# A change to a kernel

A Trainium2 kernel in raw Bass. Each change is traced through the code before it is run; then its result is given, and at the end why.

## The inputs

The reference program's inputs, by name, type and shape:

~~~text
x: float32 [4, 256, 256]
ctx_512: float32 [4, 256, 64]
g_xattn: float32 [1]
g_ffn: float32 [1]
L0_xattn_W0: float32 [8, 64, 32]
L0_xattn_a_self0: float32 [8, 32]
L0_xattn_a_neigh0: float32 [8, 32]
L0_xattn_b0: float32 [8, 32]
L0_xattn_W1: float32 [8, 256, 32]
L0_xattn_a_self1: float32 [8, 32]
L0_xattn_a_neigh1: float32 [8, 32]
L0_xattn_b1: float32 [8, 32]
L0_ffn_w_router: float32 [8, 256]
L0_ffn_wg: float32 [8, 640, 256]
L0_ffn_wu: float32 [8, 640, 256]
L0_ffn_wd: float32 [8, 256, 640]
L0_ffn_sg: float32 [2, 640, 256]
L0_ffn_su: float32 [2, 640, 256]
L0_ffn_sd: float32 [2, 256, 640]
~~~

## The kernel

This version passes the check below. Parts that the changes do not touch are left out, as marked.

~~~python
from contextlib import ExitStack
import concourse.bass as bass
from concourse import mybir
F32 = mybir.dt.float32
BF16 = mybir.dt.bfloat16
U32 = mybir.dt.uint32
I32 = mybir.dt.int32
ALU = mybir.AluOpType
ACT = mybir.ActivationFunctionType
AX = mybir.AxisListType
P = 128
B, N, D = 4, 256, 256
F_IN = 64
HEADS, FO = 8, 32
E, NSH, I = 8, 2, 640
T = B * N
HV = N // P
TT = T // P
KC = D // P
IC = I // P
TOPK = 2
SLOT_TILES = TOPK * TT + E - 1
REGION = T + P
REGIONS = E + 1
ROW = D + 8
W_COL, ID_COL = D, D + 1
QUAD = 4
UNITS = HV * HEADS // QUAD
LAYERS = 2
LEAK = 0.2
MASK = 1e10
EPS = 1e-5
BIG = 3.0e38
GU = 2 * I
W_EXP = KC * GU + IC * D
GATE_CHUNKS = ((0, 256), (256, 256), (512, 128))
PARTS = 3
SIDES = 2
PART_ROWS = 32 * PARTS
RAMPS = 12
PIECES = NSH * IC
DOWNS = ((0, 0), (0, 1), (1, 0), (1, 1))
SLOTS_IN = 6
PEELED = 4
ROUTED_LOOPS = (SLOT_TILES - 1 - PEELED) // SLOTS_IN
N_PARAMS = 2 * LAYERS * D + LAYERS * D + 2
PAIR = 2
STREAM = LAYERS * B
ALL_UNITS = STREAM * UNITS
FILL_AT = ALL_UNITS - 8
AHEAD = 3
def gate_col(i):
    c0, cw = GATE_CHUNKS[i * P // 256]
    return 2 * c0 + i * P - c0, 2 * c0 + cw + i * P - c0
def build(nc, x, ctx_t, w0, w1, params, w_router, w_experts, slots, out):
    with ExitStack() as stack:
        def sb(name, shape, dt=F32):
            return stack.enter_context(nc.sbuf_tensor(name, shape, dt))[(slice(None),) * len(shape)]
        def bank(name, shape, dt=F32):
            return stack.enter_context(nc.psum_tensor(name, shape, dt))[(slice(None),) * len(shape)]
        def sem(name):
            return stack.enter_context(nc.semaphore(name))
# ... lines 63 to 80 left out
        LATE = 4
        scratch_at = [(E - LATE) * W_EXP]
        def carve(shape, dt=F32):
            n = 1
            for s in shape[1:]:
                n *= s
            n = n if dt == F32 else (n + 1) // 2
            a = scratch_at[0]
            scratch_at[0] = a + n
# ... lines 90 to 95 left out
            return v
        x_in = [carve([P, HV, D]) if n < PAIR else sb(f"x_in{n}", [P, HV, D]) for n in range(B)]
        spare_in = tile_in.rearrange("p s r -> p (s r)")
        spare_t = tile_t.rearrange("p s k n -> p (s k n)")
# ... lines 100 to 125 left out
        ps_y = ps_pt.rearrange("p (h c d) -> p h c d", h=HV, c=PAIR)
        ps_f = bank("ps_f", [P, 512])
        ps_t = bank("ps_t", [P, 512])
        ps_o = bank("ps_o", [P, 512])
        ps_gu = bank("ps_gu", [P, 512])
        ps_chunk = (ps_gu, ps_z[:, 0, :], ps_z[:, 1, :])
# ... lines 132 to 140 left out
        dve_passed, pool_passed = sem("dve_passed"), sem("pool_passed")
        node_scores, feat_ready, feat_copied, parts_ready = sem("node_scores"), sem("feat_ready"), sem("feat_copied"), sem("parts_ready")
        z_ready, z_copied, bent_ready, max_ready = sem("z_ready"), sem("z_copied"), sem("bent_ready"), sem("max_ready")
        probs_ready, probs_turned = sem("probs_ready"), sem("probs_turned")
        probs_copied = sem("probs_copied")
        o_ready, o_read, att_ready, exp_ready = sem("o_ready"), sem("o_read"), sem("att_ready"), sem("exp_ready")
        h0_ready, h0_turned, h0_copied = sem("h0_ready"), sem("h0_turned"), sem("h0_copied")
        x_norm_ready, x_norm_turned, x_norm_copied = sem("x_norm_ready"), sem("x_norm_turned"), sem("x_norm_copied")
        rows_copied, router_ready, router_exped = sem("rows_copied"), sem("router_ready"), sem("router_exped")
        both_ready, ranks_ready, sent_ready, st_rows = sem("both_ready"), sem("ranks_ready"), sem("sent_ready"), sem("st_rows")
        gu_ready, tanh_ready, silu_ready, hid_ready = sem("gu_ready"), sem("tanh_ready"), sem("silu_ready"), sem("hid_ready")
        y_ready, y_saved, st_base = sem("y_ready"), sem("y_saved"), sem("st_base")
# ... lines 153 to 165 left out
        before = sb("before", [P, HV * E])
# ... lines 167 to 189 left out
        def _(sp):
            def load_ctx(n):
                sp.dma_start(ctx_sb[n % PAIR][0:F_IN, :], ctx_t[n]).then_inc(ld_ctx[n % PAIR], 16)
            def load_x(n):
                sp.dma_start(x_in[n], x[n * N:(n + 1) * N, :].rearrange("(h p) d -> p h d", p=P)).then_inc(ld_x[n], 16)
# ... lines 195 to 216 left out
            def load_tile(j, slot):
                row = sp.value_load(row_i[0:1, bass.ds(j, 1)], min_val=0, max_val=REGION * REGIONS - P)
                sp.dma_start(tile_in[:, slot, :], slots[bass.ds(row, P), :]).then_inc(r_ld[slot], 16)
            for j in range(SLOTS_IN):
                load_tile(j, j)
            FULL = SLOT_TILES // SLOTS_IN - 1
# ... lines 223 to 232 left out
        def _(pool):
# ... lines 234 to 265 left out
            def power(nth, c):
                pool.wait_ge(var_ready, nth + 1)
                pool.tensor_tensor(stats[c][:, :, 7:8], stats[c][:, :, 7:8], minus_half.rearrange("p (a o) -> p a o", o=1),
                                   ALU.pow).then_inc(inv_ready, 1)
            def copy_rows(n, c):
                pool.wait_ge(x_norm_ready, HV * n + HV)
                pool.sem_inc(pool_passed, 1)
                pool.tensor_copy(rows[c][1][:, :, 0:D], rows[c][0][:, :, 0:D]).then_inc(rows_copied, 1)
            def send_rows(n, c):
                pool.wait_ge(sent_ready, n + 1)
                pool.sem_inc(pool_passed, 1)
                for k in range(TOPK):
                    for half in range(HV):
                        pool.indirect_dma_start(
                            out=slots, out_offset=bass.IndirectOffsetOnAxis(ap=pos[:, c, k, half:half + 1], axis=0),
                            in_=rows[c][k][:, half, :], in_offset=None).then_inc(st_rows, 16)
# ... lines 282 to 292 left out
            def add_tile(j, slot, y_slot):
                pool.wait_ge(r_ysb, j + 1)
                pool.sem_inc(pool_passed, 1)
                pool.indirect_dma_start(
                    out=out, out_offset=bass.IndirectOffsetOnAxis(ap=tile_in[:, slot, ID_COL:ID_COL + 1].bitcast(U32), axis=0),
                    in_=y_sb[:, y_slot, :], in_offset=None, compute_op=ALU.add).then_inc(r_add, 16)
                pool.wait_ge(r_add, 16 * (j + 1))
# ... lines 300 to 305 left out
        def _(pe):
            def features(L):
                n = L % B
                if L < B:
                    pe.wait_ge(ld_ctx[n % PAIR], 16 * (n // PAIR + 1))
                    v = ctx_sb[n % PAIR]
                    src = [(v[0:F_IN, :], w0_sb[0:F_IN, :], wa_sb[0:F_IN, 0, :])]
                else:
                    pe.wait_ge(wa_ready, 2)
                    pe.wait_ge(ld_w1, 16)
                    pe.wait_ge(h0_copied, n + 1)
                    src = [(h0_t[n][:, k, :], w1_sb[:, k, :], wa_sb[:, 1 + k, :]) for k in range(KC)]
                for k, (v, w, wa) in enumerate(src):
                    mm = pe.matmul(ps_t[0:PART_ROWS, 0:N], wa, v, start=(k == 0), stop=(k == len(src) - 1))
                mm.then_inc(node_scores, 1)
                if L > 0:
                    pe.wait_ge(feat_copied, L)
                if L == STREAM - 1:
                    pe.wait_ge(router_exped, 1)
                for half in range(HV):
                    for k, (v, w, wa) in enumerate(src):
                        mm = pe.matmul(ps_f[:, half * D:(half + 1) * D], v[:, half * P:(half + 1) * P], w,
                                       start=(k == 0), stop=(k == len(src) - 1))
                mm.then_inc(feat_ready, 1)
            def scores(w):
                L, u = w // UNITS, w % UNITS
                half, quad = u // 2, u % 2
                v = parts_t[L % PAIR]
                if u == 0:
                    pe.wait_ge(parts_ready, L + 1)
                if w > 0:
                    pe.wait_ge(z_copied, w)
                for pair in range(QUAD // 2):
                    h = quad * QUAD + 2 * pair
                    pe.matmul(ps_z[:, pair, :], v[0:PART_ROWS, half * P:(half + 1) * P],
                              pick_self[0:PART_ROWS, h:h + 2, :], start=True, stop=False, skip_group_check=True)
                    for i in range(2):
                        mm = pe.matmul(ps_z[:, pair, i * N:(i + 1) * N], pick_neigh[0:PART_ROWS, h + i, :],
                                       v[0:PART_ROWS, :], start=False, stop=True, skip_group_check=True)
                mm.then_inc(z_ready, 1)
            def turn(w):
                pe.wait_ge(probs_ready, w + 1)
                if w > 0:
                    pe.wait_ge(probs_copied, w)
                for i in range(QUAD * HV):
                    mm = pe.transpose(ps_pt[:, i * P:(i + 1) * P], logits[:, w % AHEAD, i * P:(i + 1) * P], ident)
                mm.then_inc(probs_turned, 1)
            def weigh(w):
                L, u = w // UNITS, w % UNITS
                half, quad = u // 2, u % 2
                if u == 0:
                    pe.wait_ge(feat_copied, L + 1)
                    if L > 0:
                        pe.wait_ge(o_read, L)
                pe.wait_ge(probs_copied, w + 1)
                for i in range(QUAD):
                    h = quad * QUAD + i
                    for m in range(HV):
                        mm = pe.matmul(ps_o[:, half * D + h * FO:half * D + (h + 1) * FO],
                                       probs_t[:, w % 2, (i * HV + m) * P:(i * HV + m + 1) * P],
                                       feat[L % PAIR][:, m, h * FO:(h + 1) * FO],
                                       start=(m == 0), stop=(m == HV - 1))
                if u == UNITS - 1:
                    mm.then_inc(o_ready, 1)
            def turn_rows(src, done):
                for half in range(HV):
                    for k in range(KC):
                        mm = pe.transpose(ps_t[:, (k * HV + half) * P:(k * HV + half + 1) * P],
                                          src[:, half, k * P:(k + 1) * P], ident)
                mm.then_inc(done, 1)
            def turn_h0(n):
                pe.wait_ge(h0_ready, n + 1)
                turn_rows(elu[n % PAIR], h0_turned)
            def turn_x_norm(n):
                pe.wait_ge(x_norm_ready, HV * (n + 1))
                turn_rows(rows[n % PAIR][0], x_norm_turned)
            def router(n):
                pe.wait_ge(x_norm_copied, n + 1)
                if n > 0:
                    pe.wait_ge(router_exped, n)
                for half in range(HV):
                    for k in range(KC):
                        mm = pe.matmul(ps_f[:, half * E:(half + 1) * E], x_norm_t[n % PAIR][:, k, half * P:(half + 1) * P],
                                       router_w[:, k, :], start=(k == 0), stop=(k == KC - 1))
                mm.then_inc(router_ready, 1)
            def ranks(n, dst):
                pe.wait_ge(both_ready, n + 1)
                first, second = both_bf[:, 0:E], both_bf[:, E:2 * E]
                pe.matmul(dst[:, 0:E], below, first, start=True, stop=True)
                pe.matmul(dst[:, E:2 * E], below, second, start=True, stop=False)
                pe.matmul(dst[:, E:2 * E], ones_bf, first, start=False, stop=True)
                pe.matmul(dst[:, 2 * E:3 * E], ones_bf, first, start=True, stop=False)
                pe.matmul(dst[:, 2 * E:3 * E], ones_bf, second, start=False, stop=True).then_inc(ranks_ready, 1)
            def gate_up(n, i, dst):
                base = (E + i // IC) * W_EXP
                for part, col in enumerate(gate_col(i % IC)):
                    for k in range(KC):
                        a = base + k * GU + col
                        mm = pe.matmul(dst[:, part * N:(part + 1) * N], weights[:, a:a + P],
                                       x_norm_t[n % PAIR][:, k, :], start=(k == 0), stop=(k == KC - 1))
                mm.then_inc(gu_ready, 1)
            def down(n, half, e, dst):
                for i in range(IC):
                    a = (E + e) * W_EXP + KC * GU + i * D
                    mm = pe.matmul(dst, hid_shared[:, e, i, half * P:(half + 1) * P], weights[:, a:a + D],
                                   start=(e == 0 and i == 0), stop=(e == NSH - 1 and i == IC - 1))
                if half == HV - 1 and e == NSH - 1:
                    mm.then_inc(y_ready, 1)
            def filler(piece):
                if piece < 0 or piece >= PIECES + len(DOWNS):
                    return
                if piece == 0:
                    pe.wait_ge(x_norm_copied, 1)
                if piece < PIECES:
                    if piece > 0:
                        pe.wait_ge(hid_ready, piece)
                    gate_up(0, piece, ps_gu)
                else:
                    half, e = DOWNS[piece - PIECES]
                    if piece == PIECES:
                        pe.wait_ge(hid_ready, PIECES)
                    down(0, half, e, ps_gu[:, half * D:(half + 1) * D])
            pe.wait_ge(ident_ready, 1)
            pe.wait_ge(ld_w, 32)
            pe.wait_ge(wa_ready, 1)
            pe.wait_ge(pick_ready, 2)
            features(0)
            scores(0)
            features(1)
            scores(1)
            for w in range(ALL_UNITS):
                L, u = w // UNITS, w % UNITS
                if w == FILL_AT:
                    pe.wait_ge(ld_shared, 16)
                if w + 2 < ALL_UNITS:
                    scores(w + 2)
                turn(w)
                if u == 1 and 1 <= L < STREAM - 1:
                    features(L + 1)
                if u == 3 and 1 <= L <= B:
                    turn_h0(L - 1)
                if w == FILL_AT:
                    router(0)
                filler(2 * (w - FILL_AT))
                if w > 0:
                    weigh(w - 1)
                if u == 3 and L > B and L - B - 1 < PAIR:
                    turn_x_norm(L - B - 1)
                filler(2 * (w - FILL_AT) + 1)
                if w == FILL_AT + 3:
                    pe.wait_ge(feat_copied, STREAM)
                    ranks(0, ps_f)
                if w == FILL_AT + 6:
                    pe.wait_ge(sent_ready, 1)
                    router(1)
            for n in range(1, B):
                for i in range(PIECES):
                    m = PIECES * (n - 1) + i
                    if m == 0:
                        pe.wait_ge(y_saved, 1)
                    if m == 1:
                        pe.wait_ge(z_copied, ALL_UNITS)
                    if m >= 3:
                        pe.wait_ge(hid_ready, PIECES * n + i - 2)
                    gate_up(n, i, ps_chunk[m % 3])
                    if m == 0:
                        weigh(ALL_UNITS - 1)
                    if i == 6:
                        if n == 1:
                            pe.wait_ge(o_read, STREAM)
                        ranks(n, ps_o)
                if n + 1 < B:
                    turn_x_norm(n + 1)
                for e in range(NSH):
                    pe.wait_ge(hid_ready, PIECES * n + IC * (e + 1))
                    if n > 1 and e == 0:
                        pe.wait_ge(y_saved, n)
                    for half in range(HV):
                        down(n, half, e, ps_y[:, half, n % PAIR, :])
                    if n + 1 < B and e == 0:
                        router(n + 1)
            for e in range(E):
                pe.wait_ge(ld_expert[e], 16)
            def turn_in(q, r):
                j = SLOTS_IN * q + r
                pe.wait_ge(r_ld[r % SLOTS_IN], 16 * (q + r // SLOTS_IN + 1))
                if not isinstance(j, int) or j >= 1:
                    pe.wait_ge(r_xtc, j)
                for k in range(KC):
                    mm = pe.transpose(ps_t[:, k * P:(k + 1) * P], tile_in[:, r % SLOTS_IN, k * P:(k + 1) * P], ident)
                mm.then_inc(r_xt, 1)
            def gate_chunk(q, r, c, off):
                j = SLOTS_IN * q + r
                c0, cw = GATE_CHUNKS[c]
                if c == 0:
                    pe.wait_ge(r_xtc, j + 1)
                if not isinstance(j, int) or j >= 1:
                    pe.wait_ge(r_hid, 3 * j + c - 2)
                for k in range(KC):
                    mm = pe.matmul(ps_chunk[c][:, 0:2 * cw], tile_t[:, r % 2, k, :],
                                   weights[:, bass.ds(off + (k * GU + 2 * c0), 2 * cw)],
                                   start=(k == 0), stop=(k == KC - 1))
                mm.then_inc(r_gu, 1)
            def expert_at(q, r):
                e = pe.value_load(expert_i[0:1, bass.ds(SLOTS_IN * q + r, 1)], min_val=0, max_val=E - 1)
                return e * W_EXP
            def turn_hidden(q, r):
                j = SLOTS_IN * q + r
                pe.wait_ge(r_hid, 3 * j + 3)
                if not isinstance(j, int) or j >= 1:
                    pe.wait_ge(r_htc, j)
                for i in range(IC):
                    mm = pe.transpose(ps_pt[:, i * P:(i + 1) * P], hid[:, r % 2, i * P:(i + 1) * P], ident)
                mm.then_inc(r_ht, 1)
            def down_tile(q, r):
                j = SLOTS_IN * q + r
                off = expert_at(q, r)
                pe.wait_ge(r_htc, j + 1)
                if not isinstance(j, int) or j >= 1:
                    pe.wait_ge(r_ysb, j)
                for i in range(IC):
                    mm = pe.matmul(ps_o[:, 0:D], hid_t[:, r % 2, i, :],
                                   weights[:, bass.ds(off + (KC * GU + i * D), D)], start=(i == 0), stop=(i == IC - 1))
                mm.then_inc(r_y, 1)
            def step(q, r):
                s = SLOTS_IN * q + r
                inner = not isinstance(s, int)
                off = expert_at(q, r) if inner or s < SLOT_TILES else None
                if off is not None:
                    gate_chunk(q, r, 0, off)
                if inner or s >= 2:
                    down_tile(q, r - 2)
                if off is not None:
                    gate_chunk(q, r, 1, off)
                    gate_chunk(q, r, 2, off)
                if inner or s + 1 < SLOT_TILES:
                    turn_in(q, r + 1)
                if inner or 1 <= s <= SLOT_TILES:
                    turn_hidden(q, r - 1)
            pe.wait_ge(table_ready, 1)
            pe.wait_ge(y_saved, B)
            turn_in(0, 0)
            for s in range(PEELED):
                step(0, s)
            with pe.Fori(0, ROUTED_LOOPS) as q:
                for r in range(PEELED, PEELED + SLOTS_IN):
                    step(q, r)
            for s in range(PEELED + SLOTS_IN * ROUTED_LOOPS, SLOT_TILES + 2):
                step(0, s)
        @block.scalar
        def _(act):
            act.dma_start(w0_sb[0:F_IN, :], w0).then_inc(ld_w, 16)
            act.dma_start(w1_sb, w1.rearrange("(k p) n -> p k n", p=P)).then_inc(ld_w1, 16)
            act.dma_start(router_w, w_router.rearrange("(k p) e -> p k e", p=P)).then_inc(ld_w, 16)
            act.wait_ge(ld_params, 16)
            act.activation(tanh_gates, gates, ACT.Tanh).then_inc(gates_ready, 1)
            act.wait_ge(pick8_ready, SIDES * PARTS)
            act.activation(pick_self, pick8[:, 0, :].rearrange("p (h o) -> p h o", o=1).to_broadcast([P, HEADS, N]),
                           ACT.Copy).then_inc(pick_ready, 1)
            act.activation(pick_neigh, pick8[:, 1, :].rearrange("p (h o) -> p h o", o=1).to_broadcast([P, HEADS, P]),
                           ACT.Copy).then_inc(pick_ready, 1)
            def copy_features(L):
                act.wait_ge(feat_ready, L + 1)
                act.activation(feat[L % PAIR].rearrange("p a d -> p (a d)"), ps_f, ACT.Copy).then_inc(feat_copied, 1)
            def copy_scores(w):
                act.wait_ge(z_ready, w + 1)
                act.activation(logits[:, w % AHEAD, :], ps_z.rearrange("p a n -> p (a n)"), ACT.Copy).then_inc(z_copied, 1)
            def exponent(w):
                L, u = w // UNITS, w % UNITS
                act.wait_ge(max_ready, w + 1)
                for i in range(QUAD):
                    v = logits[:, w % AHEAD, i * N:(i + 1) * N]
                    s = u * QUAD + i
                    ins = act.activation(v, v, ACT.Exp, bias=neg_max[:, w % AHEAD, i:i + 1], scale=-1.0,
                                         accum_out=sums[:, L % PAIR, s:s + 1])
                ins.then_inc(probs_ready, 1)
            def copy_turned(w):
                act.wait_ge(probs_turned, w + 1)
                act.activation(probs_t[:, w % 2, :], ps_pt, ACT.Copy).then_inc(probs_copied, 1)
            def elu_exponent(L):
                act.wait_ge(att_ready, L + 1)
                act.activation(att_exp, att, ACT.Exp).then_inc(exp_ready, 1)
            def copy_h0(n):
                act.wait_ge(h0_turned, n + 1)
                act.activation(h0_t[n].rearrange("p k n -> p (k n)"), ps_t, ACT.Copy).then_inc(h0_copied, 1)
            def copy_x_norm(n):
                act.wait_ge(x_norm_turned, n + 1)
                act.activation(x_norm_t[n % PAIR].rearrange("p k n -> p (k n)"), ps_t, ACT.Copy).then_inc(x_norm_copied, 1)
            def router_exponent(n):
                act.wait_ge(router_ready, n + 1)
                if n > 0:
                    act.wait_ge(both_ready, n)
                act.activation(router_exp, ps_f[:, 0:HV * E].rearrange("p (a e) -> p a e", a=HV), ACT.Exp, scale=-1.0).then_inc(router_exped, 1)
            def tanh_piece(n, i, s):
                act.wait_ge(gu_ready, PIECES * n + i + 1)
                act.activation(gate_tanh[:, s, :], ps_chunk[s][:, 0:N], ACT.Tanh, scale=0.5).then_inc(tanh_ready, 1)
            def store_base(n):
                act.wait_ge(y_saved, n + 1)
                act.dma_start(out[n * N:(n + 1) * N, :].rearrange("(h p) d -> p h d", p=P), y_sb).then_inc(st_base, 16)
            copy_features(0)
            copy_scores(0)
            copy_features(1)
            copy_scores(1)
            exponent(0)
            for w in range(ALL_UNITS):
                L, u = w // UNITS, w % UNITS
                if w + 2 < ALL_UNITS:
                    copy_scores(w + 2)
                if w + 1 < ALL_UNITS:
                    exponent(w + 1)
                if u == 1 and L >= 1:
                    elu_exponent(L - 1)
                copy_turned(w)
                if u == 1 and 1 <= L < STREAM - 1:
                    copy_features(L + 1)
                if u == 3 and 1 <= L <= B:
                    copy_h0(L - 1)
                if u == 3 and L > B and L - B - 1 < PAIR:
                    copy_x_norm(L - B - 1)
                if w == FILL_AT:
                    router_exponent(0)
                for i in range(2 * (w - FILL_AT), 2 * (w - FILL_AT) + 2):
                    if 0 <= i < PIECES:
                        tanh_piece(0, i, 0)
                if w == FILL_AT + 6:
                    router_exponent(1)
            store_base(0)
            for n in range(1, B):
                for i in range(PIECES):
                    tanh_piece(n, i, (PIECES * (n - 1) + i) % 3)
                    if n == 1 and i == 0:
                        elu_exponent(STREAM - 1)
                if n + 1 < B:
                    copy_x_norm(n + 1)
                    router_exponent(n + 1)
                store_base(n)
            def copy_in(q, r):
                act.wait_ge(r_xt, SLOTS_IN * q + r + 1)
                act.activation(tile_t[:, r % 2, :, :].rearrange("p a b -> p (a b)"), ps_t[:, 0:D], ACT.Copy).then_inc(r_xtc, 1)
            def step(q, r):
                s = SLOTS_IN * q + r
                inner = not isinstance(s, int)
                if inner or s < SLOT_TILES:
                    for c, (c0, cw) in enumerate(GATE_CHUNKS):
                        act.wait_ge(r_gu, 3 * s + c + 1)
                        act.activation(gate_tanh[:, c, 0:cw], ps_chunk[c][:, 0:cw], ACT.Tanh, scale=0.5).then_inc(r_tanh, 1)
                if inner or s + 1 < SLOT_TILES:
                    copy_in(q, r + 1)
                if inner or s >= 1:
                    act.wait_ge(r_ht, s)
                    act.activation(hid_t[:, (r - 1) % 2, :, :].rearrange("p a b -> p (a b)"), ps_pt[:, 0:I], ACT.Copy
                                   ).then_inc(r_htc, 1)
            copy_in(0, 0)
            for s in range(PEELED):
                step(0, s)
            with act.Fori(0, ROUTED_LOOPS) as q:
                for r in range(PEELED, PEELED + SLOTS_IN):
                    step(q, r)
            for s in range(PEELED + SLOTS_IN * ROUTED_LOOPS, SLOT_TILES + 1):
                step(0, s)
        @block.vector
        def _(dve):
            count = [0]
            def link(ins):
                count[0] += 1
                ins.then_inc(dstep, 1)
                dve.wait_ge(dstep, count[0])
            dve.wait_ge(ld_params, 16)
            dve.wait_ge(ld_w, 32)
            dve.wait_ge(const_step, 4)
            n_wa = 0
            for layer, k, w, np_ in ((0, 0, w0_sb, F_IN), (1, 1, w1_sb[:, 0, :], P), (1, 2, w1_sb[:, 1, :], P)):
                if k == 1:
                    dve.wait_ge(ld_w1, 16)
                prod = wa_prod.rearrange("p a b -> p (a b)")[0:np_, :]
                dve.tensor_tensor(prod.rearrange("p (s h f) -> p s h f", s=SIDES, h=HEADS),
                                  w[0:np_, :].rearrange("p (s h f) -> p s h f", s=1, h=HEADS).to_broadcast([np_, SIDES, HEADS, FO]),
                                  a_of[0:np_, layer], ALU.mult).then_inc(wa_step, 1)
                n_wa += 1
                dve.wait_ge(wa_step, n_wa)
                ins = dve.tensor_reduce(wa_sb[0:np_, k, 0:SIDES * HEADS], prod.rearrange("p (s f) -> p s f", f=FO), AX.X, ALU.add)
                ins.then_inc(wa_step, 1)
                n_wa += 1
                dve.wait_ge(wa_step, n_wa)
                for part in range(1, PARTS):
                    ins = dve.tensor_copy(wa_sb[0:np_, k, 32 * part:32 * part + SIDES * HEADS], wa_sb[0:np_, k, 0:SIDES * HEADS])
                if k != 1:
                    ins.then_inc(wa_ready, 1)
            def normalise(src, c, nth):
                for half in range(HV):
                    dve.bn_stats(stats[c][:, half, 0:6], src[:, half, :]).then_inc(bn_ready, 1)
                dve.wait_ge(bn_ready, HV * (nth + 1))
                for half in range(HV):
                    ins = dve.bn_aggr(stats[c][:, half, 6:8], stats[c][:, half, 0:6])
                link(ins)
                dve.tensor_scalar(stats[c][:, :, 7:8], stats[c][:, :, 7:8], EPS, None, ALU.add).then_inc(var_ready, 1)
                dve.wait_ge(inv_ready, nth + 1)
            def make_mask(n):
                c = n % PAIR
                dve.wait_ge(ld_x[n], 16)
                normalise(x_in[n], c, n)
                for half in range(HV):
                    ins = dve.tensor_scalar(mask[n][:, half, :], x_in[n][:, half, :], stats[c][:, half, 6:7], stats[c][:, half, 7:8],
                                            ALU.subtract, ALU.mult)
                link(ins)
                dve.tensor_scalar(mask[n], mask[n], 1.0, MASK, ALU.subtract, ALU.mult).then_inc(mask_ready, 1)
            def split_scores(L):
                dve.wait_ge(node_scores, L + 1)
                v, z = parts_t[L % PAIR], ps_t[0:PART_ROWS, 0:N]
                link(dve.tensor_copy(v[0:PART_ROWS, :], z))
                link(dve.tensor_tensor(rest[0:PART_ROWS, :], z, v[0:PART_ROWS, :], ALU.subtract))
                link(dve.tensor_copy(v[0:64, :], rest[0:64, :]))
                dve.tensor_tensor(v[0:32, :], rest[0:32, :], v[0:32, :], ALU.subtract).then_inc(parts_ready, 1)
            def mask_max(w):
                L, u = w // UNITS, w % UNITS
                if u == 0 and L < B:
                    dve.wait_ge(mask_ready, L + 1)
                dve.wait_ge(z_copied, w + 1)
# ... lines 724 to 726 left out
                for i in range(QUAD):
                    v = logits[:, w % AHEAD, i * N:(i + 1) * N]
                    ins = dve.tensor_tensor_reduce(v, v, mask[L % B][:, u // 2, :], -1.0, BIG, ALU.add, ALU.min,
                                                   neg_max[:, w % AHEAD, i:i + 1])
                ins.then_inc(max_ready, 1)
            def divide(L):
                c = L % PAIR
                dve.wait_ge(o_ready, L + 1)
                link(dve.reciprocal(o_inv, sums[:, c, :]))
                dve.tensor_tensor(att.rearrange("p a (h f) -> p (a h) f", h=HEADS), ps_o.rearrange("p (h f) -> p h f", f=FO),
                                  o_inv.rearrange("p (h o) -> p h o", o=1).to_broadcast([P, HV * HEADS, FO]), ALU.mult
                                  ).then_inc(o_read, 1)
                dve.wait_ge(o_read, L + 1)
                dve.tensor_tensor(att, att, bias_of[:, L // B, :].rearrange("p (o d) -> p o d", o=1).to_broadcast([P, HV, D]),
                                  ALU.add).then_inc(att_ready, 1)
                dve.wait_ge(att_ready, L + 1)
                link(dve.tensor_scalar(elu[c], att, 0.0, -1.0, ALU.max, ALU.add))
            def end_elu(L):
                c = L % PAIR
                dve.wait_ge(exp_ready, L + 1)
                ins = dve.scalar_tensor_tensor(out=elu[c], in0=att_exp, scalar=1.0, in1=elu[c], op0=ALU.min, op1=ALU.add)
                if L < B:
                    ins.then_inc(h0_ready, 1)
                else:
                    link(ins)
            def after_attention(n):
                c = n % PAIR
                link(dve.scalar_tensor_tensor(out=x_in[n], in0=elu[c], scalar=tanh_gates[:, 0:1], in1=x_in[n],
                                              op0=ALU.mult, op1=ALU.add))
                normalise(x_in[n], c, B + n)
                if n >= PAIR:
                    dve.wait_ge(st_rows, 16 * TOPK * HV * (n - PAIR + 1))
                for half in range(HV):
                    dve.tensor_scalar(rows[c][0][:, half, 0:D], x_in[n][:, half, :], stats[c][:, half, 6:7], stats[c][:, half, 7:8],
                                      ALU.subtract, ALU.mult).then_inc(x_norm_ready, 1)
            def silu_up(n, ready_tanh, ready_silu, ready_hid, s, w, gate, up, dst):
                dve.wait_ge(ready_tanh, n + 1)
                dve.scalar_tensor_tensor(out=gate_silu[:, s, 0:w], in0=gate_tanh[:, s, 0:w], scalar=1.0, in1=gate,
                                         op0=ALU.add, op1=ALU.mult).then_inc(ready_silu, 1)
                dve.wait_ge(ready_silu, n + 1)
                dve.scalar_tensor_tensor(out=dst, in0=gate_silu[:, s, 0:w], scalar=0.5, in1=up,
                                         op0=ALU.mult, op1=ALU.mult).then_inc(ready_hid, 1)
            def shared_piece(n, i, s):
                silu_up(PIECES * n + i, tanh_ready, silu_ready, hid_ready, s, N, ps_chunk[s][:, 0:N],
                        ps_chunk[s][:, N:2 * N], hid_shared[:, i // IC, i % IC, :])
            def save_base(n, src):
                dve.wait_ge(y_ready, n + 1)
                if n > 0:
                    dve.wait_ge(st_base, 16 * n)
                dve.scalar_tensor_tensor(out=y_sb, in0=src, scalar=tanh_gates[:, 1:2], in1=x_in[n],
                                         op0=ALU.mult, op1=ALU.add).then_inc(y_saved, 1)
            def over_experts(ap):
                return ap.rearrange("p (t o) -> p t o", o=1).to_broadcast([P, HV, E])
            def over_tiles(ap, n=HV):
                return ap.rearrange("p (o e) -> p o e", o=1).to_broadcast([P, n, E])
            def te(ap):
                return ap.rearrange("p (t e) -> p t e", e=E)
            def choose(n):
                dve.wait_ge(router_exped, n + 1)
                link(dve.tensor_scalar(score_r, router_exp, 1.0, None, ALU.add))
                link(dve.reciprocal(score_r, score_r))
                for k in range(TOPK):
                    link(dve.tensor_reduce(best[:, k, :], score_r, AX.X, ALU.max))
                    link(dve.tensor_tensor(te(tmp_r), score_r, over_experts(best[:, k, :]), ALU.is_equal))
                    link(dve.tensor_tensor(te(tmp_r), te(tmp_r), over_tiles(ramp_pri), ALU.mult))
                    link(dve.tensor_reduce(top_r, te(tmp_r), AX.X, ALU.max))
                    link(dve.tensor_tensor(te(sel[:, k, :]), te(tmp_r), over_experts(top_r), ALU.is_equal))
                    if k == 0:
                        link(dve.scalar_tensor_tensor(out=score_r, in0=te(sel[:, 0, :]), scalar=-4.0, in1=score_r,
                                                      op0=ALU.mult, op1=ALU.add))
                dve.tensor_tensor(both_bf, sel[:, 0, :], sel[:, 1, :], ALU.add).then_inc(both_ready, 1)
            def place(n, src):
                c = n % PAIR
                link(dve.tensor_tensor(top_r, best[:, 0, :], best[:, 1, :], ALU.add))
                link(dve.reciprocal(top_r, top_r))
                dve.wait_ge(ranks_ready, n + 1)
                link(dve.tensor_tensor(te(before), te(src[:, 0:HV * E]), over_tiles(next_row), ALU.add))
                link(dve.tensor_tensor(next_row, next_row, src[:, HV * E:(HV + 1) * E], ALU.add))
                dve.wait_ge(rows_copied, n + 1)
                for k in range(TOPK):
                    link(dve.tensor_tensor(best[:, k, :], best[:, k, :], top_r, ALU.mult))
                    dve.tensor_scalar(rows[c][k][:, :, W_COL:W_COL + 1], best[:, k, :].rearrange("p (t o) -> p t o", o=1),
                                      tanh_gates[:, 1:2], None, ALU.mult)
                    dve.tensor_copy(rows[c][k][:, :, ID_COL:ID_COL + 1].bitcast(I32), token_id.rearrange("p (t o) -> p t o", o=1))
                    link(dve.tensor_tensor(sel[:, k, :], sel[:, k, :], before, ALU.mult))
                    link(dve.tensor_reduce(pos_f[:, k, :], te(sel[:, k, :]), AX.X, ALU.add))
                link(dve.tensor_scalar(token_id, token_id, float(N), None, ALU.add))
                dve.tensor_copy(pos[:, c, :, :], pos_f).then_inc(sent_ready, 1)
            def make_table():
                ev = cmp_r[:, 0:E * TT].rearrange("p (e t) -> p e t", e=E)
                link(dve.tensor_tensor(fill_r, next_row, ramp_region, ALU.subtract))
                link(dve.tensor_tensor(ev, fill_r.rearrange("p (e o) -> p e o", o=1).to_broadcast([P, E, TT]),
                                       ramp_128.rearrange("p (o t) -> p o t", o=1).to_broadcast([P, E, TT]), ALU.is_gt))
                link(dve.tensor_reduce(tiles_r[:, 0, :], ev, AX.X, ALU.add))
                prev = 0
                for shift, at in ((1, 1), (2, 2), (4, 1)):
                    v, w = tiles_r[:, prev, :], tiles_r[:, at, :]
                    dve.tensor_copy(w[:, 0:shift], v[:, 0:shift])
                    link(dve.tensor_tensor(w[:, shift:], v[:, shift:], v[:, 0:E - shift], ALU.add))
                    prev = at
                cv = cmp_r.rearrange("p (t e) -> p t e", e=E)
                ramp_over = ramp_tile.rearrange("p (t o) -> p t o", o=1).to_broadcast([P, SLOT_TILES, E])
                link(dve.tensor_tensor(cv, over_tiles(tiles_r[:, prev, :], SLOT_TILES), ramp_over, ALU.is_le))
                link(dve.tensor_reduce(expert_f, cv, AX.X, ALU.add))
                dve.tensor_scalar(expert_i, expert_f, float(E - 1), None, ALU.min)
                link(dve.tensor_tensor(cv, cv, over_tiles(tiles_r[:, 0, :], SLOT_TILES), ALU.mult))
                link(dve.tensor_reduce(start_r, cv, AX.X, ALU.add))
                link(dve.tensor_tensor(start_r, ramp_tile, start_r, ALU.subtract))
                link(dve.tensor_scalar(start_r, start_r, float(P), None, ALU.mult))
                dve.scalar_tensor_tensor(out=row_i, in0=expert_f, scalar=float(REGION), in1=start_r,
                                         op0=ALU.mult, op1=ALU.add).then_inc(table_ready, 1)
            dve.wait_ge(gates_ready, 1)
            dve.wait_ge(ramp_ready, RAMPS)
            split_scores(0)
            make_mask(0)
            mask_max(0)
            mask_max(1)
            for w in range(ALL_UNITS):
                L, u = w // UNITS, w % UNITS
                if w + 2 < ALL_UNITS:
                    mask_max(w + 2)
                if w == 0:
                    make_mask(1)
                if u == 3 and L + 2 < B:
                    make_mask(L + 2)
                if u == 0 and L >= 1:
                    divide(L - 1)
                for i in range(2 * (w - FILL_AT), 2 * (w - FILL_AT) + 2):
                    if 0 <= i < PIECES:
                        shared_piece(0, i, 0)
                if u == 1 and L < STREAM - 1:
                    split_scores(L + 1)
                if u == 1 and L >= 1:
                    end_elu(L - 1)
                if u == 1 and L > B and L - B - 1 < PAIR:
                    after_attention(L - B - 1)
                if w == FILL_AT + 2:
                    choose(0)
                if w == FILL_AT + 4:
                    place(0, ps_f)
            save_base(0, ps_gu.rearrange("p (h d) -> p h d", h=HV))
            after_attention(PAIR)
            divide(STREAM - 1)
            for n in range(1, B):
                for i in range(PIECES):
                    shared_piece(n, i, (PIECES * (n - 1) + i) % 3)
                    if n == 1 and i == 0:
                        end_elu(STREAM - 1)
                    if n == 2 and i == 1:
                        after_attention(B - 1)
                    if i == 3:
                        choose(n)
                    if i == 7:
                        place(n, ps_o)
                if n == B - 1:
                    make_table()
                save_base(n, ps_y[:, :, n % PAIR, :])
            dve.wait_ge(st_base, 16 * B)
            def hidden_chunk(q, r, c):
                c0, cw = GATE_CHUNKS[c]
                silu_up(3 * (SLOTS_IN * q + r) + c, r_tanh, r_silu, r_hid, c, cw, ps_chunk[c][:, 0:cw],
                        ps_chunk[c][:, cw:2 * cw], hid[:, r % 2, c0:c0 + cw])
            def scale_output(q, r):
                j = SLOTS_IN * q + r
                dve.wait_ge(r_y, j + 1)
                if not isinstance(j, int) or j >= 2:
                    dve.wait_ge(r_add, 16 * (j - 1))
                dve.tensor_scalar(y_sb[:, r % 2, :], ps_o[:, 0:D], tile_in[:, r % SLOTS_IN, W_COL:W_COL + 1], None, ALU.mult
                                  ).then_inc(r_ysb, 1)
            def step(q, r):
                s = SLOTS_IN * q + r
                inner = not isinstance(s, int)
                if inner or s < SLOT_TILES:
                    hidden_chunk(q, r, 0)
                if inner or s >= 2:
                    scale_output(q, r - 2)
                if inner or s < SLOT_TILES:
                    hidden_chunk(q, r, 1)
                    hidden_chunk(q, r, 2)
            for s in range(PEELED):
                step(0, s)
            with dve.Fori(0, ROUTED_LOOPS) as q:
                for r in range(PEELED, PEELED + SLOTS_IN):
                    step(q, r)
            for s in range(PEELED + SLOTS_IN * ROUTED_LOOPS, SLOT_TILES + 2):
                step(0, s)
def kernel(x, ctx_512, g_xattn, g_ffn, L0_xattn_W0, L0_xattn_a_self0, L0_xattn_a_neigh0, L0_xattn_b0,
           L0_xattn_W1, L0_xattn_a_self1, L0_xattn_a_neigh1, L0_xattn_b1, L0_ffn_w_router, L0_ffn_wg,
           L0_ffn_wu, L0_ffn_wd, L0_ffn_sg, L0_ffn_su, L0_ffn_sd):
    import numpy as np
    import concourse.bacc as bacc
    from concourse import mybir
    from concourse.bass_utils import run_bass_kernel_spmd
    def expert_rows(gate, up, down):
        n = gate.shape[0]
        g = np.asarray(gate).transpose(0, 2, 1).reshape(n, KC, P, I)
        u = np.asarray(up).transpose(0, 2, 1).reshape(n, KC, P, I)
        cols = []
        for c0, cw in GATE_CHUNKS:
            cols += [g[..., c0:c0 + cw], u[..., c0:c0 + cw]]
        gu = np.concatenate(cols, -1).transpose(0, 2, 1, 3).reshape(n, P, KC * GU)
        d = np.asarray(down).transpose(0, 2, 1).reshape(n, IC, P, D).transpose(0, 2, 1, 3).reshape(n, P, IC * D)
        return np.concatenate([gu, d], -1)
    arrays = {
        "x": np.asarray(x).reshape(T, D),
        "ctx_t": np.asarray(ctx_512).transpose(0, 2, 1),
        "w0": np.asarray(L0_xattn_W0).transpose(1, 0, 2).reshape(F_IN, HEADS * FO),
        "w1": np.asarray(L0_xattn_W1).transpose(1, 0, 2).reshape(D, HEADS * FO),
        "params": np.concatenate([np.asarray(a).reshape(-1) for a in (
            L0_xattn_a_self0, L0_xattn_a_neigh0, L0_xattn_a_self1, L0_xattn_a_neigh1,
            L0_xattn_b0, L0_xattn_b1, g_xattn, g_ffn)]),
        "w_router": np.asarray(L0_ffn_w_router).transpose(1, 0),
# ... lines 939 to 943 left out
    args = {n: nc.dram_tensor(n, a.shape, mybir.dt.from_np(a.dtype), kind="ExternalInput").ap()
            for n, a in arrays.items()}
    args["slots"] = nc.dram_tensor("slots", (REGIONS * REGION, ROW), mybir.dt.float32, kind="Internal").ap()
    args["out"] = nc.dram_tensor("out", (T + P, D), mybir.dt.float32, kind="ExternalOutput").ap()
# ... lines 948 to 951 left out
~~~

## The check

Each version is built for the chip and then run in the instruction-level simulator with its race detector on. The run must end, and the outputs must be finite and agree with the reference within bounds. A version can fail by a data race, a semaphore race, a deadlock, NaN or inf, wrong values, a read of memory that it has not written, or a refusal by the build. The simulator fills memory that was never written with NaN and refuses most reads of bytes that still belong to an earlier tile. The race detector takes semaphore waits and drains, with what follows from them, as order. Queue order serves between TensorE's matmuls and transposes, except in the row-tile case below; on another engine it does not order a compute instruction's write after an earlier compute instruction's read, whatever the distance. It also counts as data races, when nothing orders them, two engines on one PSUM bank and 32-partition quadrant, reads included; two matmuls from different row tiles of one tiling mode into one bank and quadrant; and two Pool instructions in which different Q7 cores both read or both write the same 16 partitions, the cores being counted from each operand's start partition. A wait on an engine's compute instruction covers its earlier compute instructions. Most reads of SBUF or PSUM bytes last written under another tensor's name are refused, padding included.

## Change 1, to the kernel above

~~~diff
--- before.py
+++ after.py
@@ -440,7 +440,9 @@
                 if w + 2 < ALL_UNITS:
                     scores(w + 2)
                 turn(w)
-                if u == 1 and 1 <= L < STREAM - 1:
+                if u == 0 and 1 <= L < STREAM - 1:
+                    if L >= 2:
+                        pe.wait_ge(h0_copied, min(L - 1, B))
                     features(L + 1)
                 if u == 3 and 1 <= L <= B:
                     turn_h0(L - 1)
@@ -452,12 +454,6 @@
                 if u == 3 and L > B and L - B - 1 < PAIR:
                     turn_x_norm(L - B - 1)
                 filler(2 * (w - FILL_AT) + 1)
-                if w == FILL_AT + 3:
-                    pe.wait_ge(feat_copied, STREAM)
-                    ranks(0, ps_f)
-                if w == FILL_AT + 6:
-                    pe.wait_ge(sent_ready, 1)
-                    router(1)
             for n in range(1, B):
                 for i in range(PIECES):
                     m = PIECES * (n - 1) + i
@@ -470,20 +466,26 @@
                     gate_up(n, i, ps_chunk[m % 3])
                     if m == 0:
                         weigh(ALL_UNITS - 1)
-                    if i == 6:
-                        if n == 1:
-                            pe.wait_ge(o_read, STREAM)
+                    if n == 1 and i == 2:
+                        pe.wait_ge(feat_copied, STREAM)
+                        router(1)
+                    if n == 1 and i == 4:
+                        pe.wait_ge(o_read, STREAM)
+                        ranks(0, ps_o)
+                    if n > 1 and i == 6:
                         ranks(n, ps_o)
-                if n + 1 < B:
-                    turn_x_norm(n + 1)
                 for e in range(NSH):
                     pe.wait_ge(hid_ready, PIECES * n + IC * (e + 1))
                     if n > 1 and e == 0:
                         pe.wait_ge(y_saved, n)
                     for half in range(HV):
                         down(n, half, e, ps_y[:, half, n % PAIR, :])
-                    if n + 1 < B and e == 0:
-                        router(n + 1)
+                    if e == 0 and n == 1:
+                        ranks(1, ps_o)
+                    if e == 0 and n + 1 < B:
+                        turn_x_norm(n + 1)
+                if n + 1 < B:
+                    router(n + 1)
             for e in range(E):
                 pe.wait_ge(ld_expert[e], 16)
             def turn_in(q, r):
@@ -566,6 +568,8 @@
                            ACT.Copy).then_inc(pick_ready, 1)
             def copy_features(L):
                 act.wait_ge(feat_ready, L + 1)
+                if L >= PAIR:
+                    act.wait_ge(o_ready, L - PAIR + 1)
                 act.activation(feat[L % PAIR].rearrange("p a d -> p (a d)"), ps_f, ACT.Copy).then_inc(feat_copied, 1)
             def copy_scores(w):
                 act.wait_ge(z_ready, w + 1)
@@ -627,14 +631,14 @@
                 for i in range(2 * (w - FILL_AT), 2 * (w - FILL_AT) + 2):
                     if 0 <= i < PIECES:
                         tanh_piece(0, i, 0)
-                if w == FILL_AT + 6:
-                    router_exponent(1)
             store_base(0)
             for n in range(1, B):
                 for i in range(PIECES):
                     tanh_piece(n, i, (PIECES * (n - 1) + i) % 3)
                     if n == 1 and i == 0:
                         elu_exponent(STREAM - 1)
+                    if n == 1 and i == 4:
+                        router_exponent(1)
                 if n + 1 < B:
                     copy_x_norm(n + 1)
                     router_exponent(n + 1)
@@ -849,35 +853,44 @@
                     make_mask(1)
                 if u == 3 and L + 2 < B:
                     make_mask(L + 2)
+                if u == (1 if L == 0 else 0) and L < STREAM - 1:
+                    split_scores(L + 1)
+                piece = 2 * (w - FILL_AT)
+                if 0 <= piece < PIECES:
+                    shared_piece(0, piece, 0)
                 if u == 0 and L >= 1:
                     divide(L - 1)
-                for i in range(2 * (w - FILL_AT), 2 * (w - FILL_AT) + 2):
-                    if 0 <= i < PIECES:
-                        shared_piece(0, i, 0)
-                if u == 1 and L < STREAM - 1:
-                    split_scores(L + 1)
+                if 0 <= piece < PIECES:
+                    shared_piece(0, piece + 1, 0)
                 if u == 1 and L >= 1:
                     end_elu(L - 1)
                 if u == 1 and L > B and L - B - 1 < PAIR:
                     after_attention(L - B - 1)
-                if w == FILL_AT + 2:
-                    choose(0)
-                if w == FILL_AT + 4:
-                    place(0, ps_f)
             save_base(0, ps_gu.rearrange("p (h d) -> p h d", h=HV))
-            after_attention(PAIR)
             divide(STREAM - 1)
             for n in range(1, B):
                 for i in range(PIECES):
                     shared_piece(n, i, (PIECES * (n - 1) + i) % 3)
-                    if n == 1 and i == 0:
-                        end_elu(STREAM - 1)
-                    if n == 2 and i == 1:
-                        after_attention(B - 1)
-                    if i == 3:
-                        choose(n)
-                    if i == 7:
-                        place(n, ps_o)
+                    if n == 1:
+                        if i == 0:
+                            end_elu(STREAM - 1)
+                        if i == 2:
+                            choose(0)
+                        if i == 5:
+                            place(0, ps_o)
+                        if i == 6:
+                            choose(1)
+                        if i == 8:
+                            after_attention(2)
+                        if i == 9:
+                            place(1, ps_o)
+                    else:
+                        if n == 2 and i == 1:
+                            after_attention(B - 1)
+                        if i == 3:
+                            choose(n)
+                        if i == 7:
+                            place(n, ps_o)
                 if n == B - 1:
                     make_table()
                 save_base(n, ps_y[:, :, n % PAIR, :])
~~~

### Trace

1. The hunks in order.
 - PE loop: `features(L + 1)` moves from u == 1 to u == 0, with a new `h0_copied` wait for L >= 2. It touches ps_t, ps_f, `node_scores`, `feat_ready`.
 - PE loop tail: `ranks(0, ps_f)` and `router(1)` leave the stream loop.
 - PE n loop: `router(1)` at n=1, i=2 (ps_f); `ranks(0, ps_o)` at i=4; `ranks(1, ps_o)` and `turn_x_norm(n + 1)` (ps_t) after the e=0 downs; `router(n + 1)` after both experts.
 - ACT `copy_features`: new wait `o_ready >= L - 1` for L >= 2, guarding feat.
 - ACT: `router_exponent(1)` moves to n=1, i=4.
 - DVE: `split_scores(L + 1)` moves to u == 0 for L >= 1 (it stays at u == 1 for L == 0); the shared pieces are split around `divide`; choose(0), place(0) and after_attention(2) move into n=1, where choose(1) and place(1) move to i=6 and i=9.

2. Constants: UNITS = 2*8/4 = 4, STREAM = 8, ALL_UNITS = 32, FILL_AT = 24, PIECES = 10, PAIR = 2. With `if u == 0 and 1 <= L < STREAM - 1`, the calls are features(2) at w=4, features(3) at w=8, features(4) at 12, features(5) at 16, features(6) at 20, features(7) at 24. Before the change features(7) ran at w=25.

3. First trip, features(2) at w=4. It writes ps_t, last read by split_scores(1). scores(4), issued at w=2, waits `parts_ready` 2, whose increment is the last instruction of split_scores(1). That closes it. ps_f: `feat_copied >= 2` is waited on and is met in the prologue. split_scores(2) on DVE at w=4 waits `node_scores` 3; it overwrites parts_t[0], read by scores(0..3), which are earlier PE matmuls, and matmuls complete in program order by the Trainium skill's tensor engine page. Closed.

4. New wait in `copy_features`: copy_features(2), ACT w=5, waits `o_ready` 1. That comes from weigh(3), issued by PE at w=4 after features(2). Does weigh(3) depend on that copy? weigh(3) needs `feat_copied >= 1` (waited on at weigh(0)) and `probs_copied` 4. No cycle. Last trip: copy_features(7) at ACT w=25 waits `o_ready` 6, from weigh(23) at PE w=24, where L=5. ACT alone forms no cycle here.

5. Middle trip, features(5) at w=16, L=4. The new wait is `h0_copied >= 3`. turn_h0(2) is issued at w=15 and copy_h0(2) follows on ACT at w=15, so it can be met. That also guards ps_t against copy_h0(2). features(6) at w=20 waits for 4; copy_h0(3) is at ACT w=19. Closed.

6. Last trip, features(7) at w=24, L=6: `min(5, 4)` = 4, met since w=19. But the ps_t user at w=23 is no longer turn_h0: `if u == 3 and L > B and L - B - 1 < PAIR` gives turn_x_norm(0) at L=5, and copy_x_norm(0) on ACT at w=23 reads all of ps_t. Does any wait order that read before features(7) writes `ps_t[0:PART_ROWS, 0:N]`?
 - scores(26) waits `z_copied` 26, from copy_scores(25), first in ACT's w=23.
 - turn(24) waits `probs_ready` 25, from exponent(24), and `probs_copied` 24, from copy_turned(23). Both precede copy_x_norm(0) in ACT's stream.
 - features(7) itself waits `wa_ready`, `ld_w1` and `h0_copied` 4.
 None covers copy_x_norm(0). The `x_norm_copied >= 1` wait sits in router(0), after features(7). So a PE write and an ACT read of one ps_t bank and quadrant are unordered; the Trainium skill's PSUM page says hardware does not arbitrate such a pair.

7. The rest of features(7): after the ps_t matmuls come `pe.wait_ge(feat_copied, L)` with 7, met by copy_features(6) at ACT w=21 (its `o_ready` 5 comes from weigh(19), PE w=20), and then `if L == STREAM - 1: pe.wait_ge(router_exped, 1)`. This function is not in the diff. Who raises `router_exped`? Only `router_exponent(n)`, first called at ACT w=24, and it starts with `act.wait_ge(router_ready, n + 1)`. `router_ready` is raised only by the last matmul of router(n), and the first increment is router(0)'s.

8. Where is router(0)? On PE, iteration 24 now reads: scores(26), turn(24), features(7), then `if w == FILL_AT: router(0)`. FILL_AT is 24, the same iteration, and features comes first. PE stands at `router_exped >= 1`; ACT's router_exponent(0) stands at `router_ready >= 1`; the matmul that would raise it is behind PE's wait. TensorE may pull weight loads ahead but not matmuls, and a wait in the stream is not passed. In the old code router(0) at w=24 preceded features(7) at w=25, so the wait was met. The cycle is closed and needs no particular timing.

9. Is there another raiser of `router_exped`? The printed ACT code increments it only in `router_exponent`; the parts left out in PE's stream are not between these lines. The value is 0 when PE waits, so the wait is never met.

10. Remaining places, briefly.
 - n=1: router(1) at i=2 needs `feat_copied` 8, `x_norm_copied` 2, `router_exped` 1. ranks(0, ps_o) at i=4 needs `o_read` 8 (divide(7), after weigh(31) at m=0) and `both_ready` 1 (choose(0) at DVE i=2).
 - choose(1) at DVE i=6 needs `router_exped` 2, whose exponent is at ACT i=4 and waits `both_ready` 1, met at i=2. It rewrites both_bf after place(0) waited `ranks_ready` 1, which closes against ranks(0).
 - ranks(1, ps_o) waits `both_ready` 2, raised after place(0) read ps_o. after_attention(2) at i=8 waits `st_rows` 64, from send_rows(0), which place(0) released at i=5. turn_x_norm(2) waits `x_norm_ready` 6, raised there. All close, had the run got that far.

11. Weighing. Two faults meet at w=24 in features(7). The ps_t pair of step 6 has no order; it lies a few instructions ahead of the stall, so a report as a data race is a real alternative. The cycle of step 8 stops PE and ACT on every schedule, and the run cannot end. The certain one is ranked first: the forecast is that the run stops with PE waiting on `router_exped` >= 1, with the unordered ps_t write as the second candidate.

Verdict before the run: it deadlocks (chance of passing: 2 in 100).

### Result

The version failed with a data race.

~~~text
PsumBankConflict: PSUM bank conflict (core 0): Activation READ(ps_t) and the earlier PE WRITE(ps_t) both use PSUM bank 5, partitions 0-31, and nothing orders them: the earlier instruction is PE instruction #598 and engine Activation is only synchronized with PE instructions through #582.
Prior Instruction I-1386 :  PE Matmult out=[dt.float32@ps_t_set:[[512, 96], [1, 256]]] in=[dt.float32@tile_t_set+256:[[512, 128], [1, 256]], dt.float32@wa_sb_set+192:[[288, 128], [1, 96]]] start_tensor_calc=False stop_tensor_calc=True tile_size=(128, 128) tile_position=(0, 0)  update:S[node_scores]++1
Current Instruction I-3584 : ACT Activation wait:S[x_norm_turned]>=1 out=[dt.float32@x_norm_t0_set:[[512, 128], [1, 512]]] in=[dt.float32@ps_t_set:[[512, 128], [1, 512]], 0, 1, 0] func=ActivationFunctionType.Copy  update:S[x_norm_copied]++1
~~~

## Trying a fix

Step 6: PE #598, the `node_scores` matmul of features(7), writes ps_t unordered with I-3584, copy_x_norm(0). Step 8's `router_exped` cycle shares the call. Running router(0) before features(7) supplies its `x_norm_copied >= 1` wait and releases `router_exped`, curing both; a separate wait would cure only the race.

~~~diff
--- before.py
+++ after.py
@@ -441,4 +441,6 @@
                     scores(w + 2)
                 turn(w)
+                if w == FILL_AT:
+                    router(0)
                 if u == 0 and 1 <= L < STREAM - 1:
                     if L >= 2:
@@ -447,6 +449,4 @@
                 if u == 3 and 1 <= L <= B:
                     turn_h0(L - 1)
-                if w == FILL_AT:
-                    router(0)
                 filler(2 * (w - FILL_AT))
                 if w > 0:
~~~

At w=24 router(0) waits for copy_x_norm(0), which also follows copy_features(6), so ps_t and ps_f are free. ACT can then reach router_exponent(0), because scores(26) and turn(24) precede router(0), and features(7) gets `router_exped` 1. No count changes. The n=1 order of place(0), after_attention(2), place(1) is the old one, which suits the left-out Pool schedule. The remaining risk is a left-out wait that guards carved scratch. A pass is likely. Chance of passing: 85 in 100.

The patched version passed the check.

The pass confirms that the reordered `router(0)` removes the failure; it does not test the race and the cycle apart, and the patched version was not run on a chip. The patch cures the fault. The `ps_t` matmuls of `features(7)` now follow `router(0)`, and the call stays at w=24. The forecast's words on the Pool schedule guess at left-out lines.

## Why change 1 failed

The deciding rule is the check's bank and quadrant rule: two engines on one PSUM bank and quadrant need an order between them, reads included. The Trainium skill's PSUM page supports it: the hardware does not arbitrate such a pair, and two such accesses at the same time raise an error and mostly give wrong reads. A chip could also copy node scores in place of turned rows. Harm is possible there, not run.

In the passing kernel `router(0)` at w=24, with `pe.wait_ge(x_norm_copied, n + 1)`, preceded `features(7)` at w=25, which protected `ps_t`.

The trace in hindsight. Step 6 found the reported pair and its missing wait correctly. Step 11 went wrong in the ranking: it treated the cycle as "the certain one" and the pair as "the second candidate". The detector judges order, not timing, and both accesses are issued before either engine can stall in the cycle: the `ps_t` matmuls stand ahead of `pe.wait_ge(router_exped, 1)` in `features`, and `copy_x_norm(0)` at ACT w=23 stands ahead of `router_exponent(0)` at w=24. Reading those two streams in order shows that the race is met before the deadlock.

The cycle of steps 7 to 9 holds in the printed code, though no run shows it. The patched version does not have it: `router(0)` now precedes `features(7)`, so the matmul that raises `router_ready` is issued before PE waits on `router_exped`.

To carry over. When a producer moves earlier in an engine's stream, list the waits of the blocks it now overtakes, here `router(0)` with `x_norm_copied`. If an unordered pair and a cycle both appear, check whether both accesses come before the stalled waits; if so, a detector that judges order reports the race first.
